# A change to a kernel

A Trainium2 kernel in raw Bass. Each change is traced through the code before it is run; then its result is given, and at the end why.

## The inputs

From the reference program:

~~~python
kernel_name = 'mk_seq_postln_d2_jaxref_r8_1966e7'
~~~

The reference program's inputs, by name, type and shape:

~~~text
L0_attn_x: float32 [16, 256, 128]
L0_attn_wq: float32 [128, 128]
L0_attn_wk: float32 [128, 128]
L0_attn_wv: float32 [128, 128]
L0_attn_wo: float32 [128, 128]
L0_ffn_Wfc_s: float32 [128, 512]
L0_ffn_bfc_s: float32 [512]
L0_ffn_Wproj_s: float32 [512, 128]
L0_ffn_bproj_s: float32 [128]
L0_ffn_Wr: float32 [128, 8]
L0_ffn_Wfc: float32 [8, 128, 512]
L0_ffn_bfc: float32 [8, 512]
L0_ffn_Wproj: float32 [8, 512, 128]
L0_ffn_bproj: float32 [8, 128]
L1_attn_Wq: float32 [128, 1024]
L1_attn_bq: float32 [1024]
L1_attn_Wk: float32 [128, 1024]
L1_attn_bk: float32 [1024]
L1_attn_Wv: float32 [128, 1024]
L1_attn_bv: float32 [1024]
L1_attn_Wo: float32 [1024, 128]
L1_attn_bo: float32 [128]
L1_ffn_ln_gamma: float32 [128]
L1_ffn_ln_beta: float32 [128]
L1_ffn_fc1_q: int32 [128, 512]
L1_ffn_fc1_scales: float32 [1, 512]
L1_ffn_fc1_bias: float32 [512]
L1_ffn_fc2_q: int32 [512, 128]
L1_ffn_fc2_scales: float32 [4, 128]
L1_ffn_fc2_bias: float32 [128]
~~~

## The kernel

This version passes the check below. Parts that the changes do not touch are left out, as marked.

~~~python
from contextlib import ExitStack
import numpy as np
import concourse.bass as bass
from concourse import mybir
F32 = mybir.dt.float32
BF16 = mybir.dt.bfloat16
F32R = mybir.dt.float32r
I32 = mybir.dt.int32
ALU = mybir.AluOpType
ACT = mybir.ActivationFunctionType
AX = mybir.AxisListType
P = 128
D = 128
B, S = 16, 256
N = B * S
NT = N // P
TPB = S // P
H0, DK0 = 16, 8
NS = 3
SLOTS = 6
KST = SLOTS * DK0
VW = 32
NE, HID = 8, 512
EXP = NE + 1
HC = HID // P
H1, DH1 = 16, 64
BLK = 512
NBLK = N // BLK
TBK = BLK // P
EPS = 1e-5
BIG = -1e30
UNITS = 12
GRP = 4
HG = 4
GATE_STEPS = 24
class Batch:
    def __init__(self, quad, rem, of=4, total=B):
        self.quad, self.rem, self.of, self.total = quad, rem, of, total
    def plus(self, k):
        r = self.rem + k
        return Batch(self.quad + r // self.of, r % self.of, self.of, self.total)
    def count(self, per, k=0):
        return self.quad * (self.of * per) + (self.rem * per + k)
    def fixed(self):
        return isinstance(self.quad, int)
    def index(self):
        return self.of * self.quad + self.rem if self.fixed() else None
    def valid(self):
        return not self.fixed() or 0 <= self.index() < self.total
def over_blocks(eng, step):
    step(0)
    with eng.Fori(1, NBLK) as n:
        step(n)
    step(NBLK)
def has(n):
    return not isinstance(n, int) or 0 <= n < NBLK
def wait(eng, sem, value):
    if not isinstance(value, int) or value > 0:
        eng.wait_ge(sem, value)
def over_sequences(eng, first, step):
    for b in range(first, 2):
        step(Batch(b // 4, b % 4))
    loops = (B - 4) // 4
    with eng.Fori(0, loops) as i:
        for r in range(4):
            step(Batch(i, 2 + r).plus(0))
    for b in range(2 + 4 * loops, B + 1):
        step(Batch(b // 4, b % 4))
def over_pairs(eng, step):
    for n in range(-2, 2):
        step(Batch(n // 2, n % 2, 2, NBLK))
    loops = (NBLK - 4) // 2
    with eng.Fori(0, loops) as i:
        for k in range(2, 4):
            step(Batch(i, 0, 2, NBLK).plus(k))
    for n in range(2 + 2 * loops, NBLK + 1):
        step(Batch(n // 2, n % 2, 2, NBLK))
def expert(k):
    return (k + 1) % EXP
def build(nc, t):
    ctx = ExitStack()
    with ctx:
        def sb(name, shape, dt=F32):
            return ctx.enter_context(nc.sbuf_tensor(name, shape, dt))
        def sem(name):
            return ctx.enter_context(nc.semaphore(name))
        bank = [ctx.enter_context(nc.psum_tensor(f"bank{i}", [P, 512], F32)) for i in range(8)]
        X = sb("X", [P, NT, D])
        XT = sb("XT", [P, N])
# ... lines 90 to 98 left out
        a0 = sb("a0", [P, 6, D])
        rope = sb("rope", [P, 2, S])
        identf = sb("identf", [P, P])
        identb = sb("identb", [P, P], BF16)
        maskb = sb("maskb", [P, P], BF16)
        oneh = sb("oneh", [P, H0, P], BF16)
        dtab = sb("dtab", [P, S])
        rank = sb("rank", [P, NE])
        wr = sb("wr", [P, NE])
        arenaA = sb("arenaA", [P, 8192])
        arenaB = sb("arenaB", [P, 6144])
        ET = sb("ET", [P, UNITS, 512])
        arenaC = sb("arenaC", [P, 2 * TPB * H1 * DH1])
        Vc = arenaC[:, :].rearrange("p (r t h d) -> p r t h d", r=2, t=TPB, h=H1)
        def carve(arena):
            at = [0]
            def piece(words, dt=F32):
                at[0] += words
                ap = arena[:, at[0] - words:at[0]]
                return ap if dt is F32 else ap.bitcast(dt)
            return piece
        pieceC, pieceB = carve(arenaC), carve(arenaB)
        piece2 = carve(arenaA)
        gate = piece2(NT * 32).rearrange("p (n e) -> p n e", e=32)
        gateT = piece2(NBLK * P).rearrange("p (n t) -> p n t", t=P)
        probs, ge, wt, sel1, sel2, prb2 = (piece2(NT * NE).rearrange("p (n e) -> p n e", e=NE) for _ in range(6))
        gmax, gsum, grec, top1, top2, wmax, wmax2, tsum, trec = (piece2(NT) for _ in range(9))
        hid = arenaB[:, :].rearrange("p (r c t) -> p r c t", r=3, c=HC)
        gb = piece2(TBK * EXP).rearrange("p (n e) -> p n e", e=EXP)
        gTb = piece2(P)
        b2 = piece2(TBK * D).rearrange("p (i d) -> p i d", d=D)
        QK = arenaA[:, :].rearrange("p (r k c t) -> p r k c t", r=2, k=2, c=8)
        pieceB3 = carve(arenaB)
        attT = pieceB3(8 * S).rearrange("p (c t) -> p c t", c=8)
        num = pieceB3(8 * S).rearrange("p (c t) -> p c t", c=8)
        den3, rec3 = pieceB3(S), pieceB3(S)
        PRODUCTS = ((0, 0), (0, 1), (1, 0))
        spread = pieceB3(8 * P).rearrange("p (c n) -> p c n", c=8)
        def unit3(j):
            half, k = divmod(j, 6)
            u = k // 2
            return half, k % 2, u, range(4 * half, 4 * half + 4) if u == 2 else range(4 * half + 2 * u, 4 * half + 2 * u + 2)
        def weights3(pair, odd, k):
            half, q = divmod(pair, 4)
            if k == 0:
                return ET[:, 6 * half + 2 * (q // 2) + odd, (q % 2) * S:(q % 2 + 1) * S]
            return ET[:, 6 * half + 4 + odd, q * P:(q + 1) * P]
        den_step = sem("den_step")
        spread_ready = sem("spread_ready")
        ones3 = sb("ones3", [P, HG, 32])
        pieceB4 = carve(arenaB)
        hT = pieceB4(2 * BLK).rearrange("p (r t) -> p r t", r=2)
        yT = pieceB4(2 * HC * BLK).rearrange("p (r c t) -> p r c t", r=2, c=HC)
        xn2 = pieceB4(BLK).rearrange("p (t d) -> p t d", d=D)
        f1 = sb("f1", [P, HID])
        f2 = sb("f2", [P, HC, D])
# ... lines 155 to 161 left out
        fd = pieceC4(2 * HID).rearrange("p (a n) -> p a n", a=2)
        pieceD4 = carve(arenaC)
        base4 = pieceD4(2 * BLK).rearrange("p (r t d) -> p r t d", r=2, d=D)
        yo = pieceD4(BLK).rearrange("p (t d) -> p t d", d=D)
        half_bias = pieceD4(D)
        bst4 = sb("bst4", [P, TBK, 6])
        mv4 = sb("mv4", [P, TBK, 2])
        veps4 = sb("veps4", [P, TBK])
        rstd4 = sb("rstd4", [P, TBK])
        stack = arenaA[:, :].bitcast(BF16).rearrange("p (r k h t) -> p r k h t", r=4, k=2, h=8)
        xb = pieceC(2 * S).rearrange("p (r t) -> p r t", r=2)
        ropet = pieceC(4 * S).rearrange("p (k a t) -> p k a t", k=2, a=2)
        qk = pieceC(2 * S).rearrange("p (k t) -> p k t", k=2)
        rem1 = pieceC(2 * S).rearrange("p (k t) -> p k t", k=2)
        parts = pieceC(NS * S, BF16).rearrange("p (s k t) -> p s k t", s=NS, k=2)
        V0 = pieceB(4 * TPB * H0 * VW).rearrange("p (r t h d) -> p r t h d", r=4, t=TPB, h=H0)
        av0 = pieceB(2 * 512).rearrange("p (a n) -> p a n", a=2)
        nm = sb("nm", [P, TPB, H0])
        nmr = sb("nmr", [P, TPB, H0])
# ... lines 181 to 185 left out
        yres = sb("yres", [P, TBK, D])
        bst = sb("bst", [P, TBK, 6])
        mv = sb("mv", [P, TBK, 2])
        veps = sb("veps", [P, TBK])
        rstd = sb("rstd", [P, TBK])
        mhalf = sb("mhalf", [P, TBK])
        epsc = sb("epsc", [P, TBK])
        beat = sb("beat", [P, UNITS + 1])
        xn = sb("xn", [P, TBK, D])
        with ExitStack() as stage2:
            w1 = stage2.enter_context(nc.sbuf_tensor("w1", [P, EXP, HID], F32))
            w2 = stage2.enter_context(nc.sbuf_tensor("w2", [P, EXP, HC, D], F32))
        wide = H1 * DH1
        wqkv0 = sb("wqkv0", [P, 3, wide], F32R)
        spread_r = sb("spread_r", [P, 8, P], F32R)
        wqkv = [wqkv0, sb("wqkv1", [P, 3, wide], F32R)]
        xt3 = sb("xt3", [P, 2, 2, S], F32R)
        recs = sb("recs", [P, 2, S], F32R)
        scr = nc.dram_tensor("scr", (2, 2, NS, DK0, H0, S), BF16).ap()
        a0_in = sem("a0_in")
        rope_in = sem("rope_in")
        w_in = sem("w_in")
        wr_in = sem("wr_in")
        x_in = sem("x_in")
        xb_in = [sem("xb_in0"), sem("xb_in1")]
        w1_in = sem("w1_in")
        w3_in = sem("w3_in")
        w4_in = sem("w4_in")
# ... lines 214 to 222 left out
        max_ready = sem("max_ready")
# ... lines 224 to 227 left out
        sc_ready = sem("sc_ready")
        exp_done = sem("exp_done")
        sel_done = sem("sel_done")
        av_ready = sem("av_ready")
# ... lines 232 to 243 left out
        xT_copied = sem("xT_copied")
# ... lines 245 to 252 left out
        up_ready = sem("up_ready")
        gelu_done = sem("gelu_done")
        down_ready = sem("down_ready")
        acc_done = sem("acc_done")
        ln2_step = sem("ln2_step")
        rstd2_step = sem("rstd2_step")
        xn2_done = sem("xn2_done")
        xn2_kept = sem("xn2_kept")
        xT2_ready = sem("xT2_ready")
        xT2_copied = sem("xT2_copied")
        xt3_done = sem("xt3_done")
        w_coarse = sem("w_coarse")
        w_fine = sem("w_fine")
        ones_step = sem("ones_step")
        p3_ready = sem("p3_ready")
        relu_done = sem("relu_done")
        v3_done = sem("v3_done")
        s3_ready = sem("s3_ready")
        s3_taken = sem("s3_taken")
        num_ready = sem("num_ready")
        num_copied = sem("num_copied")
        att3_done = sem("att3_done")
# ... lines 275 to 279 left out
        deq_step = sem("deq_step")
# ... lines 281 to 295 left out
        def _(sp):
            def load_block(b):
                if not b.valid():
                    return
                wait(sp, proj_done, b.plus(-2).count(3, 3) if not b.fixed() or b.index() >= 2 else 0)
                at = b.count(S)
                src = t["xT"][:, at:at + S] if b.fixed() else t["xT"][:, bass.ds(at, S)]
                sp.dma_start(xb[:, b.rem % 2, :], src).then_inc(xb_in[b.rem % 2], 16)
# ... lines 304 to 353 left out
            def store(n):
                if has(n):
                    sp.wait_ge(xo_done, n + 1)
                    out = t["out"].rearrange("(n p) d -> p n d", p=P)
                    out = out[:, n * TBK:(n + 1) * TBK, :] if isinstance(n, int) else out[:, bass.ds(n * TBK, TBK), :]
                    sp.dma_start(out, xn[:, :, :]).then_inc(out_done, 16)
# ... lines 360 to 362 left out
        def _(pe):
            def head_rows(h):
                lo = 64 * (h // 8)
                return slice(lo, lo + KST), h % 8
# ... lines 367 to 451 left out
            def transpose_max(b):
                pe.wait_ge(nm_step, b.count(5, 5))
                wait(pe, ln_step, b.count(5, -9))
                if b.fixed():
                    wait(pe, v_copied, min(b.index() + 2, B))
                ps = bank[6][:, 0:S // 2].bitcast(BF16)
                for i in range(TPB):
                    last = nc.tensor.transpose(ps[:, i * P:(i + 1) * P],
                                               nmp[:, i].rearrange("p a s h -> p (a s h)"), identb[:, :])
                last.then_inc(nmt_ready, 1)
            def transpose_att(b):
                pe.wait_ge(att_done, b.count(2, 2))
                for i in range(TPB):
                    last = nc.tensor.transpose(bank[7][:, i * P:(i + 1) * P], att0[:, i, :], identf[:, :])
                last.then_inc(attT_ready, 1)
            def out_project(b):
                pe.wait_ge(attT_copied, b.count(1, 1))
                for i in range(TPB):
                    last = nc.tensor.matmul(bank[6][:, i * D:(i + 1) * D], attT0[:, i * P:(i + 1) * P], a0[:, 5, :],
                                            start=True, stop=True)
                last.then_inc(wo_ready, 1)
            def transpose_norm(b):
                pe.wait_ge(xn_done, b.count(1, 1))
                for i in range(TPB):
                    last = nc.tensor.transpose(bank[7][:, i * P:(i + 1) * P], xn[:, i, :], identf[:, :])
                last.then_inc(xT_ready, 1)
            def route(first, end):
                for i in range(first, end):
                    last = nc.tensor.matmul(bank[2][:, i * NE:(i + 1) * NE], XT[:, i * P:(i + 1) * P], wr[:, :],
                                            start=True, stop=True)
                return last
# ... lines 483 to 485 left out
                def scores(n):
                    for _ in range(n):
                        if now.valid():
                            score_unit(now, done["s"])
                        done["s"] += 1
                def maxima(n):
                    for _ in range(n):
                        if nxt.valid():
                            max_unit(nxt, done["m"])
                        done["m"] += 1
# ... lines 496 to 540 left out
            over_sequences(pe, -2, step)
            pe.wait_ge(xT_copied, B)
            pe.wait_ge(exp_done, B * UNITS)
            pe.wait_ge(max_taken, B * UNITS)
            pe.wait_ge(av_copied, 2 * B)
            pe.wait_ge(ln_step, 5 * B)
            route(NT - TPB, NT).then_inc(route_ready, 1)
            pe.wait_ge(w1_in, (2 + 2 * EXP) * 16)
            pe.wait_ge(gate_step, 4)
            def transpose_gates(half):
                if half == 0:
                    pe.wait_ge(gate_step, GATE_STEPS)
                wait(pe, gateT_copied, half)
                for i in range(4):
                    n = 4 * half + i
                    last = nc.tensor.transpose(bank[7][:, i * P:(i + 1) * P], gate[:, n * TBK:(n + 1) * TBK, :]
                                               .rearrange("p n e -> p (n e)"), identf[:, :])
                last.then_inc(gateT_ready, 1)
            def up(n, e):
                x = XT[:, n * BLK:(n + 1) * BLK] if isinstance(n, int) else XT[:, bass.ds(n * BLK, BLK)]
                for c in range(HC):
                    wait(pe, gelu_done, n * (EXP * HC) + (e * HC + c - 3))
                    nc.tensor.matmul(bank[c][:, :], w1[:, expert(e), c * P:(c + 1) * P], x, start=True, stop=True).then_inc(up_ready, 1)
            def down(n, e):
                pe.wait_ge(gelu_done, n * (EXP * HC) + (e * HC + HC))
                wait(pe, acc_done, n * EXP + (e - 2))
                ps = bank[4 + e % 3]
                if e == EXP - 1:
                    pe.wait_ge(gTb_done, n + 1)
                for i in range(TBK):
                    out = ps[:, i * D:(i + 1) * D]
                    if e == EXP - 1:
                        nc.tensor.matmul(out, gTb[:, :], b2[:, i, :], start=True, stop=False, skip_group_check=True)
                    for c in range(HC):
                        last = nc.tensor.matmul(out, hid[:, e % 3, c, i * P:(i + 1) * P], w2[:, expert(e), c, :],
                                                start=(e < EXP - 1 and c == 0), stop=(c == HC - 1), skip_group_check=True)
                last.then_inc(down_ready, 1)
            def transpose_block(n):
                pe.wait_ge(xn2_done, n + 1)
                wait(pe, xT2_copied, n)
                for i in range(TBK):
                    last = nc.tensor.transpose(bank[7][:, i * P:(i + 1) * P], xn[:, i, :], identf[:, :])
                last.then_inc(xT2_ready, 1)
            def moe(n):
                if has(n):
                    up(n, 0)
                for e in range(1, EXP):
                    if has(n):
                        up(n, e)
                    if isinstance(n, int) and n == 0 and e in (3, 4):
                        transpose_gates(e - 3)
                    if e == 3 and has(n - 1):
                        transpose_block(n - 1)
                    if has(n):
                        down(n, e - 1)
                if has(n):
                    down(n, EXP - 1)
            over_blocks(pe, moe)
            pe.wait_ge(xT2_copied, NBLK)
            pe.wait_ge(acc_done, NBLK * EXP)
            pe.wait_ge(w3_in, 14 * 16)
            pe.wait_ge(w_coarse, 4)
# ... lines 603 to 659 left out
            def spread3(b, v):
                if v == 0:
                    pe.wait_ge(den_step, b.count(7, 7))
                    wait(pe, ln3_step, b.count(6, -5))
                wait(pe, att3_done, b.count(HG, v - 1))
                for i in range(2):
                    for part in range(2):
                        last = nc.tensor.matmul(bank[6 + v % 2][:, i * S:(i + 1) * S],
                                                spread_r[:, 2 * v + i, :], recs[:, part, :],
                                                start=(part == 0), stop=(part == 1))
                last.then_inc(spread_ready, 1)
            def out_project3(b):
                pe.wait_ge(att3_done, b.count(HG, HG))
                for i in range(TPB):
                    for c in range(8):
                        last = nc.tensor.matmul(bank[6][:, i * D:(i + 1) * D], attT[:, c, i * P:(i + 1) * P],
                                                wo[:, c, :], start=(c == 0), stop=(c == 7), skip_group_check=True)
                last.then_inc(o3_ready, 1)
# ... lines 678 to 695 left out
            def transpose4(n):
                pe.wait_ge(h_done, n.count(1, 1))
                wait(pe, hT_copied, n.count(1))
                for i in range(TBK):
                    last = nc.tensor.transpose(bank[7][:, i * P:(i + 1) * P], xn2[:, i, :], identf[:, :])
                last.then_inc(hT_ready, 1)
            def up4(n):
                pe.wait_ge(hT_copied, n.count(1, 1))
                for c in range(HC):
                    wait(pe, silu_done, n.count(HC, c - 3))
                    nc.tensor.matmul(bank[c][:, :], f1[:, c * P:(c + 1) * P], hT[:, n.rem, :],
                                     start=True, stop=True).then_inc(up4_ready, 1)
            def down4(n, half):
                if half == 0:
                    pe.wait_ge(silu_done, n.count(HC, HC))
                    wait(pe, z_step, n.count(9, -8))
                for i in (2 * half, 2 * half + 1):
                    for c in range(HC):
                        last = nc.tensor.matmul(bank[4 + n.rem][:, i * D:(i + 1) * D],
                                                yT[:, n.rem, c, i * P:(i + 1) * P], f2[:, c, :],
                                                start=(c == 0), stop=(c == HC - 1))
                if half == 1:
                    last.then_inc(down4_ready, 1)
            def ffn(n):
                nxt, prev = n.plus(1), n.plus(-1)
                if n.valid():
                    up4(n)
                if prev.valid():
                    down4(prev, 0)
                if nxt.valid():
                    transpose4(nxt)
                if prev.valid():
                    down4(prev, 1)
            over_pairs(pe, ffn)
        @block.vector
        def _(dve):
# ... lines 732 to 740 left out
            def pass_on():
                nc.vector.tensor_copy(beat[:, UNITS:UNITS + 1], mhalf[:, 0:1])
            def rotate(b):
                for k in range(2):
                    dve.wait_ge(proj_done, b.count(3, k + 1))
                    nc.vector.tensor_tensor(ropet[:, k], bank[6 + k][:, :].rearrange("p (a t) -> p a t", a=2),
                                            rope[:, :, :], op=ALU.mult).then_inc(rope_read, 1)
                dve.wait_ge(rope_read, b.count(2, 2))
                wait(dve, part_step, b.count(3, 0))
                nc.vector.tensor_tensor(qk[:, :, :], ropet[:, :, 0, :], ropet[:, :, 1, :], op=ALU.add).then_inc(rope_step, 1)
                dve.wait_ge(rope_step, b.count(1, 1))
                wait(dve, scr_out, b.count(96, 0))
                nc.vector.tensor_copy(parts[:, 0], qk[:, :, :]).then_inc(part1, 1)
            def take_max(b, j):
                g, u = divmod(j, 3)
                dve.wait_ge(max_ready, b.count(UNITS, j + 1))
                if j == 0:
                    wait(dve, nm_step, b.count(5, 0))
                if u == 0:
                    out, keys = nm[:, 0, 4 * g:4 * g + 4], P
                else:
                    out, keys = nm[:, 1, 4 * g + 2 * u - 2:4 * g + 2 * u], S
                nc.vector.tensor_reduce(out, bank[2 + j % 2][:, :].rearrange("p (h k) -> p h k", k=keys),
                                        axis=AX.X, op=ALU.max, negate=True).then_inc(max_taken, 1)
# ... lines 765 to 777 left out
            def normalise(b, a):
                dve.wait_ge(avT_ready, b.count(2, a + 1))
                av = bank[7 - a][:, :].rearrange("p (n d) -> p n d", d=VW)
                nc.vector.reciprocal(rden[:, a], av[:, :, DK0:DK0 + 1]).then_inc(rden_done, 1)
                dve.wait_ge(rden_done, b.count(2, a + 1))
                if a == 0:
                    wait(dve, attT_ready, b.count(1, 0))
                half = att0[:, :, a * D // 2:(a + 1) * D // 2].rearrange("p t (h d) -> p t h d", d=DK0)
                nc.vector.tensor_tensor(half, av[:, :, 0:DK0].rearrange("p (t h) d -> p t h d", t=TPB),
                                        rden[:, a].rearrange("p (t h) d -> p t h d", t=TPB)
                                        .to_broadcast([P, TPB, H0 // 2, DK0]), op=ALU.mult).then_inc(att_done, 1)
# ... lines 789 to 803 left out
            def apply_norm(b):
                dve.wait_ge(rstd_step, b.count(2, 2))
                wait(dve, xT_ready, b.count(1, 0))
                wait(dve, xn_kept, b.count(1, 0))
                for i in range(TPB):
                    last = nc.vector.tensor_scalar(xn[:, i, :], yres[:, i, :], mv[:, i, 0:1], rstd[:, i:i + 1],
                                                   ALU.subtract, ALU.mult)
                last.then_inc(xn_done, 1)
# ... lines 812 to 829 left out
            def gated(ins):
                steps[0] += 1
                ins.then_inc(gate_step, 1)
                dve.wait_ge(gate_step, steps[0])
            def every(ap):
                return ap.rearrange("p (n o) -> p n o", o=1).to_broadcast([P, NT, NE])
# ... lines 836 to 861 left out
            def block_of(n):
                return X[:, n * TBK:(n + 1) * TBK, :] if isinstance(n, int) else X[:, bass.ds(n * TBK, TBK), :]
# ... lines 864 to 885 left out
            def moe(n):
                if not has(n):
                    return
                wait(dve, acc_done, n * EXP)
                g = gate[:, n * TBK:(n + 1) * TBK, 0:EXP] if isinstance(n, int) else gate[:, bass.ds(n * TBK, TBK), 0:EXP]
                nc.vector.tensor_copy(gb[:, :, :], g).then_inc(gb_done, 1)
                dve.wait_ge(gb_done, n + 1)
                for e in range(EXP):
                    accumulate(n, e)
                dve.wait_ge(acc_done, n * EXP + EXP)
                for i in range(TBK):
                    nc.vector.bn_stats(bst[:, i, :], yres[:, i, :]).then_inc(ln2_step, 1)
                dve.wait_ge(ln2_step, n * 8 + 4)
                pass_on()
                for i in range(TBK):
                    nc.vector.bn_aggr(mv[:, i, :], bst[:, i, :]).then_inc(ln2_step, 1)
                dve.wait_ge(rstd2_step, n * 2 + 2)
                wait(dve, xT2_ready, n)
                wait(dve, xn2_kept, n)
                for i in range(TBK):
                    last = nc.vector.tensor_scalar(xn[:, i, :], yres[:, i, :], mv[:, i, 0:1], rstd[:, i:i + 1],
                                                   ALU.subtract, ALU.mult)
                last.then_inc(xn2_done, 1)
            dve.wait_ge(xn_kept, B)
            over_blocks(dve, moe)
            dve.wait_ge(w3_in, 14 * 16)
            dve.wait_ge(deq_step, 4)
            dve.wait_ge(xn2_kept, NBLK)
            dve.wait_ge(down_ready, NBLK * EXP)
            for k, w in enumerate((wq, wk, wv)):
                dve.wait_ge(w_coarse, k + 1)
                nc.vector.tensor_tensor(wqkv[1][:, k, :], w[:, :], wqkv[0][:, k, :].bitcast(F32),
                                        op=ALU.subtract).then_inc(w_fine, 1)
            def add_bias3(b, u):
                dve.wait_ge(p3_ready, b.count(UNITS, u + 9))
                if u == 0:
                    wait(dve, num_ready, b.count(8, -8))
                i, half = divmod(u, 2)
                out = Vc[:, b.rem % 2, i, half * 8:(half + 1) * 8, :].rearrange("p h d -> p (h d)")
                nc.vector.tensor_tensor(out, bank[u % 2][:, :], bv[:, half * 512:(half + 1) * 512],
                                        op=ALU.add).then_inc(v3_done, 1)
            def weight3(b, j):
                dve.wait_ge(s3_ready, b.count(UNITS, j + 1))
                half, odd, u, pairs = unit3(j)
                if j % 6 == 0:
                    wait(dve, num_ready, b.count(8, 4 * half - 4))
                if u == 2:
                    shape, tab = [P, 4, P], dtab[:, 0:P]
                else:
                    shape, tab = [P, 2, S], dtab[:, :]
                nc.vector.tensor_tensor(ET[:, j, :].rearrange("p (h q) -> p h q", h=shape[1]),
                                        bank[2 + j % 2][:, :].rearrange("p (h q) -> p h q", h=shape[1]),
                                        tab[:, None, :].to_broadcast(shape), op=ALU.mult).then_inc(s3_taken, 1)
            def divide3(b, g):
                dve.wait_ge(num_copied, b.count(HG, g + 1))
                dve.wait_ge(spread_ready, b.count(HG, g + 1))
                if g == 0:
                    wait(dve, o3_ready, b.count(1, 0))
                nc.vector.tensor_tensor(attT[:, 2 * g:2 * g + 2, :].rearrange("p c t -> p (c t)"),
                                        num[:, 2 * g:2 * g + 2, :].rearrange("p c t -> p (c t)"), bank[6 + g % 2][:, :],
                                        op=ALU.mult).then_inc(att3_done, 1)
            def invert3(b, half):
# ... lines 948 to 954 left out
                dve.wait_ge(den_step, b.count(7, 3 * half + 2))
                nc.vector.tensor_copy(recs[:, 0, q], rec3[:, q]).then_inc(den_step, 1)
                dve.wait_ge(den_step, b.count(7, 3 * half + 3))
                nc.vector.tensor_tensor(recs[:, 1, q], rec3[:, q], recs[:, 0, q].bitcast(F32),
                                        op=ALU.subtract).then_inc(den_step, 1)
            def residual3(b):
                dve.wait_ge(o3_ready, b.count(1, 1))
# ... lines 962 to 964 left out
                nc.vector.tensor_tensor(yres[:, 0:TPB, :], bank[6][:, 0:TPB * D].rearrange("p (t d) -> p t d", d=D),
                                        x, op=ALU.add).then_inc(ln3_step, 1)
                dve.wait_ge(ln3_step, b.count(6, 1))
                nc.vector.tensor_tensor(yres[:, 0:TPB, :], yres[:, 0:TPB, :],
                                        bo[:, None, :].to_broadcast([P, TPB, D]), op=ALU.add).then_inc(ln3_step, 1)
                dve.wait_ge(ln3_step, b.count(6, 2))
                for i in range(TPB):
# ... lines 972 to 976 left out
            def apply3(b):
                dve.wait_ge(rstd3_step, b.count(2, 2))
                at = b.count(TPB)
                for i in range(TPB):
                    x = X[:, at + i, :] if b.fixed() else X[:, bass.ds(at + i, 1), :].rearrange("p o d -> p (o d)")
                    last = nc.vector.tensor_scalar(x, yres[:, i, :], mv[:, i, 0:1], rstd[:, i:i + 1],
                                                   ALU.subtract, ALU.mult)
                last.then_inc(xn3_done, 1)
# ... lines 985 to 1004 left out
            def tile4(n, i):
                at = n.count(TBK, i)
                return X[:, at, :] if n.fixed() else X[:, bass.ds(at, 1), :].rearrange("p o d -> p (o d)")
            def moments(n):
                wait(dve, h_done, n.count(1))
                for i in range(TBK):
                    nc.vector.bn_stats(bst4[:, i, :], tile4(n, i)).then_inc(pre_step, 1)
                dve.wait_ge(pre_step, n.count(8, 4))
                pass_on()
                for i in range(TBK):
                    nc.vector.bn_aggr(mv4[:, i, :], bst4[:, i, :]).then_inc(pre_step, 1)
            def apply_pre(n):
                dve.wait_ge(prstd_step, n.count(2, 2))
                wait(dve, hT_ready, n.count(1))
                for i in range(TBK):
                    last = nc.vector.tensor_scalar(xn2[:, i, :], tile4(n, i), mv4[:, i, 0:1], rstd4[:, i:i + 1],
                                                   ALU.subtract, ALU.mult)
                last.then_inc(h_done, 1)
# ... lines 1023 to 1035 left out
            def apply_last(n):
                dve.wait_ge(rstd4_step, n.count(2, 2))
                wait(dve, out_done, n.count(16))
                for i in range(TBK):
                    last = nc.vector.tensor_scalar(xn[:, i, :], yo[:, i, :], mv[:, i, 0:1], rstd[:, i:i + 1],
                                                   ALU.subtract, ALU.mult)
                last.then_inc(xo_done, 1)
            def ffn(n):
                nxt2, prev = n.plus(2), n.plus(-1)
                if prev.valid():
                    residual4(prev)
                if nxt2.valid():
                    moments(nxt2)
                if prev.valid():
                    apply_last(prev)
                if nxt2.valid():
                    apply_pre(nxt2)
            over_pairs(dve, ffn)
        @block.scalar
        def _(act):
            def load_later(b):
                part = {-1: 0, 0: 1, 1: 2, 14: 3, 15: 4}.get(b.index() if b.fixed() else None)
                if part is None:
                    return
                if part == 0:
                    act.dma_start(b1[:, :, :], t["b1"]).then_inc(w1_in, 16)
                for e in range(2 * part, min(2 * part + 2, EXP)):
                    act.dma_start(w1[:, e, :], t["w1s"] if e == 0 else t["w1"][e - 1]).then_inc(w1_in, 16)
                    act.dma_start(w2[:, e], (t["w2s"] if e == 0 else t["w2"][e - 1])
                                  .rearrange("(c p) n -> p c n", p=P)).then_inc(w1_in, 16)
            def exponentials(b, j):
                act.wait_ge(sc_ready, b.count(UNITS, j + 1))
                if j % 3 == 0:
                    wait(act, av_ready, b.count(4, j // 3 - 3))
                nc.scalar.activation(ET[:, j, :], bank[j % 2][:, :], ACT.Exp, scale=DK0 ** -0.5).then_inc(exp_done, 1)
            def copy_values(b):
                act.wait_ge(proj_done, b.count(3, 3))
                wait(act, av_ready, b.count(4, -12))
                nc.scalar.activation(V0[:, b.rem, :, :, 0:DK0],
                                     bank[6][:, 0:TPB * D].rearrange("p (t h d) -> p t h d", t=TPB, d=DK0),
                                     ACT.Copy).then_inc(v_copied, 1)
            def copy_av(b, a):
                act.wait_ge(av_ready, b.count(4, 2 * a + 2))
                wait(act, avT_ready, b.count(2, a - 1))
                nc.scalar.activation(av0[:, a], bank[4 + a][:, :], ACT.Copy).then_inc(av_copied, 1)
            def second_part(b):
                act.wait_ge(part_step, b.count(3, 1))
                nc.scalar.activation(parts[:, 1], rem1[:, :, :], ACT.Copy).then_inc(part_step, 1)
            def copy_att(b):
                act.wait_ge(attT_ready, b.count(1, 1))
                wait(act, wo_ready, b.count(1, 0))
                nc.scalar.activation(attT0[:, :], bank[7][:, 0:S], ACT.Copy).then_inc(attT_copied, 1)
            def copy_tokens(b):
                act.wait_ge(xT_ready, b.count(1, 1))
                at = b.count(S)
                x = XT[:, at:at + S] if b.fixed() else XT[:, bass.ds(at, S)]
                nc.scalar.activation(x, bank[7][:, 0:S], ACT.Copy).then_inc(xT_copied, 1)
            def copy_max(b):
                act.wait_ge(nmt_ready, b.count(1, 1))
                nc.scalar.activation(nmt[:, :], bank[6][:, 0:S // 2].bitcast(BF16), ACT.Copy).then_inc(nmt_copied, 1)
            def step(b):
                nxt, nxt2, prev = b.plus(1), b.plus(2), b.plus(-1)
# ... lines 1098 to 1108 left out
                    if j == 1 and prev.valid():
                        copy_av(prev, 1)
                    if j == 9 and b.valid():
                        copy_av(b, 0)
                if nxt.valid():
                    copy_max(nxt)
                load_later(b)
            act.wait_ge(consts, 1)
            over_sequences(act, -2, step)
            act.wait_ge(gate_step, 4)
            nc.scalar.activation(prb2, probs, ACT.Exp).then_inc(gate_exp, 1)
            def moe(n):
                for e in range(EXP):
                    if has(n):
                        for c in range(HC):
                            act.wait_ge(up_ready, n * (EXP * HC) + (e * HC + c + 1))
                            if c == 0:
                                wait(act, down_ready, n * EXP + (e - 2))
                            nc.scalar.activation(hid[:, e % 3, c, :], bank[c][:, :], ACT.Gelu_apprx_tanh,
                                                 bias=b1[:, expert(e), c:c + 1]).then_inc(gelu_done, 1)
                    if isinstance(n, int) and n == 0 and e in (3, 4):
                        half = e - 3
                        act.wait_ge(gateT_ready, half + 1)
                        nc.scalar.activation(gateT[:, 4 * half:4 * half + 4, :].rearrange("p n t -> p (n t)"),
                                             bank[7][:, :], ACT.Copy).then_inc(gateT_copied, 1)
                    if e == 3 and has(n - 1):
                        act.wait_ge(xT2_ready, n)
                        m = n - 1
                        x = XT[:, m * BLK:(m + 1) * BLK] if isinstance(m, int) else XT[:, bass.ds(m * BLK, BLK)]
                        nc.scalar.activation(x, bank[7][:, :], ACT.Copy).then_inc(xT2_copied, 1)
            over_blocks(act, moe)
            act.wait_ge(w3_in, 14 * 16)
            act.wait_ge(up_ready, NBLK * EXP * HC)
            for k, w in enumerate((wq, wk, wv)):
                nc.scalar.activation(wqkv[0][:, k, :], w[:, :], ACT.Copy).then_inc(w_coarse, 1)
            act.wait_ge(down_ready, NBLK * EXP)
            nc.scalar.activation(spread_r[:, :, :], spread, ACT.Copy).then_inc(w_coarse, 1)
            def cosformer(b):
                nxt, prev = b.plus(1), b.plus(-1)
                def copy_num(b, g):
                    act.wait_ge(num_ready, b.count(8, 2 * g + 2))
                    wait(act, att3_done, b.count(HG, g - 3))
                    nc.scalar.activation(num[:, 2 * g:2 * g + 2, :].rearrange("p c t -> p (c t)"), bank[4][:, :], ACT.Copy).then_inc(num_copied, 1)
                for j in range(UNITS):
                    if j < 8 and nxt.valid():
                        act.wait_ge(p3_ready, nxt.count(UNITS, j + 1))
                        if j == 0:
                            wait(act, s3_ready, nxt.count(UNITS, -UNITS))
# ... lines 1157 to 1180 left out
        def _(pool):
            zero = pool.to_reg(0.0)
            def split(b):
                pool.wait_ge(part1, b.count(1, 1))
                nc.gpsimd.tensor_tensor(rem1[:, :, :], qk[:, :, :], parts[:, 0], op=ALU.subtract).then_inc(part_step, 1)
                pool.wait_ge(part_step, b.count(3, 2))
                nc.gpsimd.tensor_tensor(parts[:, 2], rem1[:, :, :], parts[:, 1], op=ALU.subtract).then_inc(part_step, 1)
            def select(b, j):
                pool.wait_ge(exp_done, b.count(UNITS, j + 1))
                nc.gpsimd.tensor_tensor(beat[:, j:j + 1], mhalf[:, 0:1], mhalf[:, 0:1], op=ALU.add)
                if j % 3 == 2:
                    e, n = ET[:, j, :].rearrange("p (h q) -> p h q", q=P), 4
                else:
                    e, n = ET[:, j, :].rearrange("p (h q) -> p h q", q=S)[:, :, 0:P], 2
                nc.gpsimd.affine_select(out=e, in_=e, compare_op=ALU.is_ge, fill=zero, base=0,
                                        pattern=[[0, n], [1, P]], channel_multiplier=-1).then_inc(sel_done, 1)
            def deviation(b):
                pool.wait_ge(ln_step, b.count(5, 5))
                nc.gpsimd.tensor_tensor(veps[:, 0:TPB], mv[:, 0:TPB, 1], epsc[:, 0:TPB], op=ALU.add).then_inc(rstd_step, 1)
                pool.wait_ge(rstd_step, b.count(2, 1))
                nc.gpsimd.tensor_tensor(rstd[:, 0:TPB], veps[:, 0:TPB], mhalf[:, 0:TPB], op=ALU.pow).then_inc(rstd_step, 1)
            def keep(b):
                pool.wait_ge(xn_done, b.count(1, 1))
                at = b.count(TPB)
                x = X[:, at:at + TPB, :] if b.fixed() else X[:, bass.ds(at, TPB), :]
                nc.gpsimd.tensor_copy(x, xn[:, 0:TPB, :]).then_inc(xn_kept, 1)
            def step(b):
                nxt2, prev = b.plus(2), b.plus(-1)
                for j in range(UNITS):
                    if b.valid():
                        select(b, j)
                    if j == 3 and nxt2.valid():
                        split(nxt2)
                    if j == 7 and prev.valid():
                        deviation(prev)
                    if j == 10 and prev.valid():
                        keep(prev)
            pool.wait_ge(consts, 1)
            over_sequences(pool, -2, step)
            pool.wait_ge(fq_in, 64)
            for a in range(2):
                nc.gpsimd.tensor_scalar(fd[:, a], fq[:, a], -128.0, None, ALU.add).then_inc(deq_step, 1)
                pool.wait_ge(deq_step, 2 * a + 1)
                w = f1[:, :] if a == 0 else f2[:, :, :].rearrange("p c n -> p (c n)")
                nc.gpsimd.tensor_tensor(w, fd[:, a], fs[:, a], op=ALU.mult).then_inc(deq_step, 1)
            def deviations(ready, at, step_sem, tiles, base, mv=mv, veps=veps, rstd=rstd):
                pool.wait_ge(ready, at)
                nc.gpsimd.tensor_tensor(veps[:, 0:tiles], mv[:, 0:tiles, 1], epsc[:, 0:tiles], op=ALU.add).then_inc(step_sem, 1)
                pool.wait_ge(step_sem, base + 1)
                nc.gpsimd.tensor_tensor(rstd[:, 0:tiles], veps[:, 0:tiles], mhalf[:, 0:tiles], op=ALU.pow).then_inc(step_sem, 1)
            def moe(n):
                if has(n):
                    wait(pool, down_ready, n * EXP)
                    if isinstance(n, int) and n == 0:
                        pool.wait_ge(gateT_copied, 2)
                    g = gateT[:, n, :] if isinstance(n, int) else gateT[:, bass.ds(n, 1), :].rearrange("p o t -> p (o t)")
                    nc.gpsimd.tensor_copy(gTb[:, :], g).then_inc(gTb_done, 1)
                    deviations(ln2_step, n * 8 + 8, rstd2_step, TBK, n * 2)
                    pool.wait_ge(xn2_done, n + 1)
                    x = X[:, n * TBK:(n + 1) * TBK, :] if isinstance(n, int) else X[:, bass.ds(n * TBK, TBK), :]
                    nc.gpsimd.tensor_copy(x, xn[:, :, :]).then_inc(xn2_kept, 1)
            over_blocks(pool, moe)
            pool.wait_ge(xT2_copied, NBLK)
            pool.wait_ge(down_ready, NBLK * EXP)
            def cosformer(b):
                nxt2, prev = b.plus(2), b.plus(-1)
                if nxt2.valid():
                    wait(pool, p3_ready, nxt2.count(UNITS, -UNITS))
                    at = nxt2.count(S)
                    x = XT[:, at:at + S] if nxt2.fixed() else XT[:, bass.ds(at, S)]
                    hi, lo = xt3[:, nxt2.rem % 2, 0, :], xt3[:, nxt2.rem % 2, 1, :]
                    nc.gpsimd.tensor_copy(hi, x).then_inc(xt3_done, 1)
                    pool.wait_ge(xt3_done, nxt2.count(2, 1))
                    nc.gpsimd.tensor_tensor(beat[:, 0:1], mhalf[:, 0:1], mhalf[:, 0:1], op=ALU.add)
                    nc.gpsimd.tensor_tensor(lo, x, hi.bitcast(F32), op=ALU.subtract).then_inc(xt3_done, 1)
                if prev.valid():
                    deviations(ln3_step, prev.count(6, 6), rstd3_step, TPB, prev.count(2, 0))
            over_sequences(pool, -2, cosformer)
            pool.wait_ge(xn3_done, B)
            pool.wait_ge(num_ready, 8 * B)
            nc.gpsimd.tensor_tensor(half_bias[:, :], fb2[:, :], mhalf[:, 0:1].to_broadcast([P, D]), op=ALU.mult).then_inc(bias_step, 1)
            def twice(n):
                at = n.count(TBK)
                x = X[:, at:at + TBK, :] if n.fixed() else X[:, bass.ds(at, TBK), :]
                wait(pool, z_step, n.count(9, -8))
                nc.gpsimd.tensor_tensor(base4[:, n.rem], x, x, op=ALU.add).then_inc(base_step, 1)
                pool.wait_ge(base_step, n.count(2, 1))
                nc.gpsimd.tensor_tensor(base4[:, n.rem], base4[:, n.rem], half_bias[:, None, :].to_broadcast([P, TBK, D]),
                                        op=ALU.subtract).then_inc(base_step, 1)
            def ffn(n):
                nxt2, prev = n.plus(2), n.plus(-1)
                if prev.valid():
                    deviations(z_step, prev.count(9, 9), rstd4_step, TBK, prev.count(2))
                if nxt2.valid():
                    deviations(pre_step, nxt2.count(8, 8), prstd_step, TBK, nxt2.count(2), mv4, veps4, rstd4)
                if n.valid():
                    if n.fixed() and n.index() == 0:
                        pool.wait_ge(bias_step, 1)
                    twice(n)
            over_pairs(pool, ffn)
def constants():
    bf16 = mybir.dt.np(BF16)
    half = DK0 // 2
# ... lines 1284 to 1288 left out
    at = np.arange(P)
# ... lines 1290 to 1307 left out
    b2 = np.zeros((TBK, 32, TBK, D), np.float32)
    for k in range(TBK):
        b2[k, 0, k] = i["L0_ffn_bproj_s"]
# ... lines 1311 to 1322 left out
def kernel(**inputs):
# ... lines 1324 to 1328 left out
    t = {k: nc.dram_tensor(f"in_{k}", v.shape, mybir.dt.from_np(v.dtype), kind="ExternalInput").ap()
         for k, v in given.items()}
    t["out"] = nc.dram_tensor("out", (N, D), F32, kind="ExternalOutput").ap()
# ... lines 1332 to 1335 left out
~~~

## The check

Each version is built for the chip and then run in the instruction-level simulator with its race detector on. The run must end, and the outputs must be finite and agree with the reference within bounds. A version can fail by a data race, a semaphore race, a deadlock, NaN or inf, wrong values, a read of memory that it has not written, or a refusal by the build. The simulator fills memory that was never written with NaN and refuses most reads of bytes that still belong to an earlier tile.

## Change 1, to the kernel above

~~~diff
--- before.py
+++ after.py
@@ -33,6 +33,7 @@
 GRP = 4
 HG = 4
 GATE_STEPS = 24
+ARENA2 = -(-(NT * 32 + NBLK * P + 6 * NT * NE + 9 * NT + TBK * EXP + P + TBK * D) // 64) * 64
 class Batch:
     def __init__(self, quad, rem, of=4, total=B):
         self.quad, self.rem, self.of, self.total = quad, rem, of, total
@@ -105,9 +106,7 @@
         dtab = sb("dtab", [P, S])
         rank = sb("rank", [P, NE])
         wr = sb("wr", [P, NE])
-        arenaA = sb("arenaA", [P, 8192])
         arenaB = sb("arenaB", [P, 6144])
-        ET = sb("ET", [P, UNITS, 512])
         arenaC = sb("arenaC", [P, 2 * TPB * H1 * DH1])
         Vc = arenaC[:, :].rearrange("p (r t h d) -> p r t h d", r=2, t=TPB, h=H1)
         def carve(arena):
@@ -118,16 +117,6 @@
                 return ap if dt is F32 else ap.bitcast(dt)
             return piece
         pieceC, pieceB = carve(arenaC), carve(arenaB)
-        piece2 = carve(arenaA)
-        gate = piece2(NT * 32).rearrange("p (n e) -> p n e", e=32)
-        gateT = piece2(NBLK * P).rearrange("p (n t) -> p n t", t=P)
-        probs, ge, wt, sel1, sel2, prb2 = (piece2(NT * NE).rearrange("p (n e) -> p n e", e=NE) for _ in range(6))
-        gmax, gsum, grec, top1, top2, wmax, wmax2, tsum, trec = (piece2(NT) for _ in range(9))
-        hid = arenaB[:, :].rearrange("p (r c t) -> p r c t", r=3, c=HC)
-        gb = piece2(TBK * EXP).rearrange("p (n e) -> p n e", e=EXP)
-        gTb = piece2(P)
-        b2 = piece2(TBK * D).rearrange("p (i d) -> p i d", d=D)
-        QK = arenaA[:, :].rearrange("p (r k c t) -> p r k c t", r=2, k=2, c=8)
         pieceB3 = carve(arenaB)
         attT = pieceB3(8 * S).rearrange("p (c t) -> p c t", c=8)
         num = pieceB3(8 * S).rearrange("p (c t) -> p c t", c=8)
@@ -141,8 +130,8 @@
         def weights3(pair, odd, k):
             half, q = divmod(pair, 4)
             if k == 0:
-                return ET[:, 6 * half + 2 * (q // 2) + odd, (q % 2) * S:(q % 2 + 1) * S]
-            return ET[:, 6 * half + 4 + odd, q * P:(q + 1) * P]
+                return ET3[:, 6 * half + 2 * (q // 2) + odd, (q % 2) * S:(q % 2 + 1) * S]
+            return ET3[:, 6 * half + 4 + odd, q * P:(q + 1) * P]
         den_step = sem("den_step")
         spread_ready = sem("spread_ready")
         ones3 = sb("ones3", [P, HG, 32])
@@ -168,7 +157,6 @@
         mv4 = sb("mv4", [P, TBK, 2])
         veps4 = sb("veps4", [P, TBK])
         rstd4 = sb("rstd4", [P, TBK])
-        stack = arenaA[:, :].bitcast(BF16).rearrange("p (r k h t) -> p r k h t", r=4, k=2, h=8)
         xb = pieceC(2 * S).rearrange("p (r t) -> p r t", r=2)
         ropet = pieceC(4 * S).rearrange("p (k a t) -> p k a t", k=2, a=2)
         qk = pieceC(2 * S).rearrange("p (k t) -> p k t", k=2)
@@ -192,15 +180,41 @@
         epsc = sb("epsc", [P, TBK])
         beat = sb("beat", [P, UNITS + 1])
         xn = sb("xn", [P, TBK, D])
+        with ExitStack() as stage1:
+            def sb1(name, shape, dt=F32):
+                return stage1.enter_context(nc.sbuf_tensor(name, shape, dt))
+            arenaA = sb1("arenaA", [P, 8192])
+            ET = sb1("ET", [P, UNITS, 512])
+            w1 = sb1("w1", [P, EXP, HID])
         with ExitStack() as stage2:
-            w1 = stage2.enter_context(nc.sbuf_tensor("w1", [P, EXP, HID], F32))
-            w2 = stage2.enter_context(nc.sbuf_tensor("w2", [P, EXP, HC, D], F32))
+            def sb2(name, shape, dt=F32):
+                return stage2.enter_context(nc.sbuf_tensor(name, shape, dt))
+            arena2 = sb2("arena2", [P, ARENA2])
+            xp = sb2("xp", [P, 2, BLK], F32R)
+            w1_coarse = sb2("w1_coarse", [P, EXP, HID], F32R)
+            sb2("unused", [P, 8192 + UNITS * 512 - ARENA2 - 2 * BLK - EXP * HID])
+            w1_fine = sb2("w1_fine", [P, EXP, HID], F32R)
+            w2 = sb2("w2", [P, EXP, HC, D])
+        w1p = (w1_coarse, w1_fine)
+        arenaA3 = sb("arenaA3", [P, 8192])
+        ET3 = sb("ET3", [P, UNITS, 512])
         wide = H1 * DH1
         wqkv0 = sb("wqkv0", [P, 3, wide], F32R)
         spread_r = sb("spread_r", [P, 8, P], F32R)
         wqkv = [wqkv0, sb("wqkv1", [P, 3, wide], F32R)]
         xt3 = sb("xt3", [P, 2, 2, S], F32R)
         recs = sb("recs", [P, 2, S], F32R)
+        piece2 = carve(arena2)
+        gate = piece2(NT * 32).rearrange("p (n e) -> p n e", e=32)
+        gateT = piece2(NBLK * P).rearrange("p (n t) -> p n t", t=P)
+        probs, ge, wt, sel1, sel2, prb2 = (piece2(NT * NE).rearrange("p (n e) -> p n e", e=NE) for _ in range(6))
+        gmax, gsum, grec, top1, top2, wmax, wmax2, tsum, trec = (piece2(NT) for _ in range(9))
+        hid = arenaB[:, :].rearrange("p (r c t) -> p r c t", r=3, c=HC)
+        gb = piece2(TBK * EXP).rearrange("p (n e) -> p n e", e=EXP)
+        gTb = piece2(P)
+        b2 = piece2(TBK * D).rearrange("p (i d) -> p i d", d=D)
+        QK = arenaA3[:, :].rearrange("p (r k c t) -> p r k c t", r=2, k=2, c=8)
+        stack = arenaA[:, :].bitcast(BF16).rearrange("p (r k h t) -> p r k h t", r=4, k=2, h=8)
         scr = nc.dram_tensor("scr", (2, 2, NS, DK0, H0, S), BF16).ap()
         a0_in = sem("a0_in")
         rope_in = sem("rope_in")
@@ -262,6 +276,8 @@
         xT2_copied = sem("xT2_copied")
         xt3_done = sem("xt3_done")
         w_coarse = sem("w_coarse")
+        w1_split = sem("w1_split")
+        xp_done = sem("xp_done")
         w_fine = sem("w_fine")
         ones_step = sem("ones_step")
         p3_ready = sem("p3_ready")
@@ -557,10 +573,16 @@
                                                .rearrange("p n e -> p (n e)"), identf[:, :])
                 last.then_inc(gateT_ready, 1)
             def up(n, e):
-                x = XT[:, n * BLK:(n + 1) * BLK] if isinstance(n, int) else XT[:, bass.ds(n * BLK, BLK)]
+                if e == 0:
+                    pe.wait_ge(xp_done, 2 * n + 2)
+                if isinstance(n, int) and n == 0:
+                    pe.wait_ge(w1_split, EXP + e + 1)
                 for c in range(HC):
                     wait(pe, gelu_done, n * (EXP * HC) + (e * HC + c - 3))
-                    nc.tensor.matmul(bank[c][:, :], w1[:, expert(e), c * P:(c + 1) * P], x, start=True, stop=True).then_inc(up_ready, 1)
+                    for k, (v, u) in enumerate(PRODUCTS):
+                        last = nc.tensor.matmul(bank[c][:, :], w1p[v][:, expert(e), c * P:(c + 1) * P], xp[:, u, :],
+                                                start=(k == 0), stop=(k == 2))
+                    last.then_inc(up_ready, 1)
             def down(n, e):
                 pe.wait_ge(gelu_done, n * (EXP * HC) + (e * HC + HC))
                 wait(pe, acc_done, n * EXP + (e - 2))
@@ -933,7 +955,7 @@
                     shape, tab = [P, 4, P], dtab[:, 0:P]
                 else:
                     shape, tab = [P, 2, S], dtab[:, :]
-                nc.vector.tensor_tensor(ET[:, j, :].rearrange("p (h q) -> p h q", h=shape[1]),
+                nc.vector.tensor_tensor(ET3[:, j, :].rearrange("p (h q) -> p h q", h=shape[1]),
                                         bank[2 + j % 2][:, :].rearrange("p (h q) -> p h q", h=shape[1]),
                                         tab[:, None, :].to_broadcast(shape), op=ALU.mult).then_inc(s3_taken, 1)
             def divide3(b, g):
@@ -1115,6 +1137,12 @@
                 load_later(b)
             act.wait_ge(consts, 1)
             over_sequences(act, -2, step)
+            act.wait_ge(max_ready, UNITS * B)
+            act.wait_ge(av_ready, 4 * B)
+            act.wait_ge(w1_in, (2 + 2 * EXP) * 16)
+            for k in range(EXP):
+                e = expert(k)
+                nc.scalar.activation(w1_coarse[:, e, :], w1[:, e, :], ACT.Copy).then_inc(w1_split, 1)
             act.wait_ge(gate_step, 4)
             nc.scalar.activation(prb2, probs, ACT.Exp).then_inc(gate_exp, 1)
             def moe(n):
@@ -1217,6 +1245,23 @@
                         keep(prev)
             pool.wait_ge(consts, 1)
             over_sequences(pool, -2, step)
+            def split_block(n):
+                wait(pool, up_ready, n * (EXP * HC))
+                nc.gpsimd.tensor_tensor(beat[:, 0:1], mhalf[:, 0:1], mhalf[:, 0:1], op=ALU.add)
+                x = XT[:, n * BLK:(n + 1) * BLK] if isinstance(n, int) else XT[:, bass.ds(n * BLK, BLK)]
+                nc.gpsimd.tensor_copy(xp[:, 0, :], x).then_inc(xp_done, 1)
+                pool.wait_ge(xp_done, 2 * n + 1)
+                nc.gpsimd.tensor_tensor(beat[:, 1:2], mhalf[:, 0:1], mhalf[:, 0:1], op=ALU.add)
+                nc.gpsimd.tensor_tensor(xp[:, 1, :], x, xp[:, 0, :].bitcast(F32), op=ALU.subtract).then_inc(xp_done, 1)
+            pool.wait_ge(sc_ready, UNITS * B)
+            pool.wait_ge(max_ready, UNITS * B)
+            pool.wait_ge(xT_copied, B)
+            split_block(0)
+            for k in range(EXP):
+                e = expert(k)
+                pool.wait_ge(w1_split, EXP + k)
+                nc.gpsimd.tensor_tensor(w1_fine[:, e, :], w1[:, e, :], w1_coarse[:, e, :].bitcast(F32),
+                                        op=ALU.subtract).then_inc(w1_split, 1)
             pool.wait_ge(fq_in, 64)
             for a in range(2):
                 nc.gpsimd.tensor_scalar(fd[:, a], fq[:, a], -128.0, None, ALU.add).then_inc(deq_step, 1)
@@ -1229,16 +1274,20 @@
                 pool.wait_ge(step_sem, base + 1)
                 nc.gpsimd.tensor_tensor(rstd[:, 0:tiles], veps[:, 0:tiles], mhalf[:, 0:tiles], op=ALU.pow).then_inc(step_sem, 1)
             def moe(n):
+                if has(n) and not (isinstance(n, int) and n == 0):
+                    split_block(n)
+                if has(n - 1):
+                    deviations(ln2_step, n * 8, rstd2_step, TBK, n * 2 - 2)
+                    pool.wait_ge(xn2_done, n)
+                    at = (n - 1) * TBK
+                    x = X[:, at:at + TBK, :] if isinstance(n, int) else X[:, bass.ds(at, TBK), :]
+                    nc.gpsimd.tensor_copy(x, xn[:, :, :]).then_inc(xn2_kept, 1)
                 if has(n):
                     wait(pool, down_ready, n * EXP)
                     if isinstance(n, int) and n == 0:
                         pool.wait_ge(gateT_copied, 2)
                     g = gateT[:, n, :] if isinstance(n, int) else gateT[:, bass.ds(n, 1), :].rearrange("p o t -> p (o t)")
                     nc.gpsimd.tensor_copy(gTb[:, :], g).then_inc(gTb_done, 1)
-                    deviations(ln2_step, n * 8 + 8, rstd2_step, TBK, n * 2)
-                    pool.wait_ge(xn2_done, n + 1)
-                    x = X[:, n * TBK:(n + 1) * TBK, :] if isinstance(n, int) else X[:, bass.ds(n * TBK, TBK), :]
-                    nc.gpsimd.tensor_copy(x, xn[:, :, :]).then_inc(xn2_kept, 1)
             over_blocks(pool, moe)
             pool.wait_ge(xT2_copied, NBLK)
             pool.wait_ge(down_ready, NBLK * EXP)
~~~

### Trace

1. Hunks in order.
 - `ARENA2`: a new word count.
 - `arenaA`, `ET`, the `piece2` views, `QK` and `stack` leave their early place.
 - `weights3` and `weight3` now use `ET3`.
 - New scopes: stage1 holds `arenaA`, `ET`, `w1`. Stage2 holds `arena2`, `xp`, `w1_coarse`, `unused`, `w1_fine`, `w2`. After both come `arenaA3` and `ET3`, then the old `wqkv0`, `spread_r`, `wqkv1`, `xt3`, `recs`.
 - New semaphores `w1_split` and `xp_done`.
 - PE `up`: three F32R products into `bank[0..3]`, with new waits.
 - ACT: 9 copies into `w1_coarse` before `prb2`.
 - Pool: `split_block` and 9 subtractions into `w1_fine`; `moe` handles block n-1's deviation and keep inside trip n.

2. Sizes in words.
 - `ARENA2`: 1024 + 1024 + 1728 + 288 + 36 + 128 + 512 = 4740, rounded to 4800.
 - `unused`: 8192 + 6144 - 4800 - 1024 - 4608 = 3904, positive.
 - Stage1 offsets: `arenaA` 0..8192, `ET` 8192..14336, `w1` 14336..18944.
 - Stage2 offsets: `arena2` 0..4800, `xp` 4800..5824, `w1_coarse` 5824..10432, `unused` ..14336, `w1_fine` 14336..18944, `w2` 18944..23552.
 - After: `arenaA3` 0..8192, `ET3` ..14336, `wqkv0` ..17408, `spread_r` ..18432, `wqkv1` ..21504, `xt3` ..22528, `recs` ..23040.
 - The peak was 8192 + 6144 + 9216 = 23552 and is still 23552, so there is no growth. Every size is a multiple of 128 bytes, so `w1_fine` sits exactly on `w1`.

3. Are moved names used before definition? `weights3`, `weight3` and the engine functions are closures called later. `carve`, `arenaB` and `NE` precede the new place. Lines 90 to 98, 155 to 161 and 181 to 185 are left out and not guessed at.

4. `arena2` carves in the old order from the same base as `arenaA`, so each `piece2` view covers the same `stack` words as before. The old waits for `gate`, `probs` and `b2` still fit. `b2` ends at 4740, below `xp`.

5. Does `xp` overwrite live `stack` words? `split_block(0)` follows `pool.wait_ge(sc_ready, UNITS * B)` and `pool.wait_ge(max_ready, UNITS * B)`, both 192, the last score and maximum matmuls. `score_unit` and `max_unit` bodies are left out, but their units are what these semaphores count. XT is covered by `pool.wait_ge(xT_copied, B)`, 16, so all eight XT blocks are written.

6. Does `w1_coarse` overwrite live words? It covers `stack` from 5824 and `ET` units 0 to 4. ACT waits `max_ready` 192 and `av_ready` 64. Its last `exponentials(15, 11)` already waited `sc_ready` 192. `av_ready` 64 is the last value matmul group of batch 15, the reader of `ET`; the wait of that group on `sel_done` is in the left-out `weigh_values`. Nothing printed leaves a reader behind.

7. Is `w1` loaded before ACT reads it? `act.wait_ge(w1_in, (2 + 2 * EXP) * 16)` is 320. `load_later` issues `b1` plus experts 0,1 / 2,3 / 4,5 / 6,7 / 8 at b = -1, 0, 1, 14, 15: 19 DMAs, all before this wait in ACT's own order. The twentieth, presumably `b2`, is issued in left-out lines. PE already waited for the same 320 before its first `up`. By the Trainium skill a DMA's data has landed only at its full count, and 320 is the full total, so partial completions cannot meet it.

8. `w1_split`: ACT adds 9. Pool k=0 waits 9, reachable only by all nine ACT copies since Pool has added none. k=4 waits 13, k=8 waits 17. PE `up(0, e)` waits `EXP + e + 1`: 10 at e=0, 18 at e=8. Both sides use `expert(e)`, so the e-th wait covers the right expert. Values above 9 come from Pool alone. No second set of increments can meet any wait.

9. In-place subtraction: Pool reads `w1[:, e, :]` and writes the same words as `w1_fine`. ACT's read of `w1[e]` completed at count 9. Each element lands where it was read, and the Trainium skill gives each core its own 16 partitions, so no other core reads them. PE never reads `w1` any more.

10. `xp_done`: 2 per block, Pool only. Pool waits 2n+1 before using the coarse half; PE waits 2n+2. Block 0: 1 and 2; block 4: 9 and 10; block 7: 15 and 16. Overwrite for n≥1 waits `up_ready` at 36n. `up_ready` now increments only on `last` of three, so still 36 per block, and PE matmuls complete in program order. ACT's `gelu` wait counts stay valid.

11. Can ACT overwrite XT block n-1 while Pool reads it? The write waits `xT2_ready` n, which follows PE `up(n-1, ...)`, which waited `xp_done` 2n, set after Pool's second read. Closed by `pe.wait_ge(xp_done, 2 * n + 2)`.

12. Operand legality. `w1p` is [128,128] F32R, `xp[:, u, :]` is [128,512] F32R, and the output is 512 fp32, one bank. `w1_coarse` is written F32R by ACT (like `wqkv0`), `w1_fine` and `xp` F32R by Pool (like `xt3`). No Pool operand is in PSUM. `start=(k == 0)` opens each bank's only group. `bank[c]` waits `gelu_done` e·4+c-3, the reader of its previous content. Products hi·hi, hi·lo, lo·hi drop only lo·lo, which is tiny.

13. Pool `moe` reordered. n=0: no split, `has(-1)` false, `gTb` for block 0. Register n in 1..7: split, deviation at `ln2_step` 8n, base 2n-2, keep after `xn2_done` n, then `gTb`. n=8: only block 7's deviation and keep, `at` = 28. With m = n-1 these equal the removed values 8m+8, 2m, m+1.

14. Is there a cycle? Trip n: the split needs `up_ready` 36n, hence PE's ups of block n-1. Those run past `transpose_block(n-2)` at e=3, which needs `xn2_done` n-1, supplied through Pool's deviation in trip n-1, already past. `down(n-1, 8)` needs `gTb_done` n, also issued in trip n-1. Then DVE finishes block n-1, its `ln2_step` reaches 8n, Pool keeps, and `gTb(n)` needs `down_ready` 9n. PE meanwhile does `up(n, 0..3)`, since `xp_done` 2n+2 came first in the trip. DVE's `xn2_kept` n is met in trip n before block n's normalisation. For n=0, `gateT_copied` 2 needs only `up(0, 0..4)` and `gate_step`; Pool's fine splits precede. ACT reaches `prb2` after nine copies that wait on nothing later. No cycle appears.

15. `rstd` and `veps` reuse: Pool's write for block n-1 follows `xn2_done` n-1 from the previous trip's keep, so DVE has finished reading. `beat[:, 0:1]` and `beat[:, 1:2]` are Pool-only; DVE's `pass_on` uses column 12.

16. Stage 3 overlay: `wqkv0` over `w1_fine` follows `up_ready` 288. `spread_r` and `wqkv1` follow `down_ready` 72, which PE reaches after every `up`. `QK` over `xp` and `w1_coarse` is fed by projections issued after all ups, and `ET3` is written after `s3_ready`. The late dequantisation on Pool still precedes DVE's `deq_step` 4.

17. Weighing: no fault found. The riskiest new access is ACT's `w1_coarse` write over `stack` and `ET`, closed by `act.wait_ge(av_ready, 4 * B)` with `max_ready` 192. What remains open is left-out code: the issue condition of the `b2` load, and any unseen use of these arenas. The forecast is a pass.

Verdict before the run: it passes the check (chance of passing: 85 in 100).

### Result

The version passed the check.

## Why change 1 passed

A near version failed with a data race:

~~~text
RaceCondition: Single-core race (core 0)
READ(w2) without proper synchronization with prior op WRITE(f1) which is Pool instruction #484, but this READ is only synchronized with Pool instructions through #482.
Prior Instruction I-9950 :  PL TensorTensor wait:S[deq_step]>=1 out=[dt.float32@f1_set:[[512, 128], [1, 512]]] in=[dt.float32@arenaC_set+2048:[[4096, 128], [1, 512]], dt.float32@arenaC_set+1024:[[4096, 128], [1, 512]]] op=AluOpType.mult  update:S[deq_step]++1
[cut]
~~~

From that version to this one (the hunks that bear on the fault; 2 others are left out):

~~~diff
--- before.py
+++ after.py
@@ -109,28 +109,4 @@
         arenaB = sb("arenaB", [P, 6144])
         arenaC = sb("arenaC", [P, 2 * TPB * H1 * DH1])
-        with ExitStack() as stage1:
-            def sb1(name, shape, dt=F32):
-                return stage1.enter_context(nc.sbuf_tensor(name, shape, dt))
-            arenaA = sb1("arenaA", [P, 8192])
-            ET = sb1("ET", [P, UNITS, 512])
-            w1 = sb1("w1", [P, EXP, HID])
-        with ExitStack() as stage2:
-            def sb2(name, shape, dt=F32):
-                return stage2.enter_context(nc.sbuf_tensor(name, shape, dt))
-            arena2 = sb2("arena2", [P, ARENA2])
-            xp = sb2("xp", [P, 2, BLK], F32R)
-            w1_coarse = sb2("w1_coarse", [P, EXP, HID], F32R)
-            sb2("unused", [P, 8192 + UNITS * 512 - ARENA2 - 2 * BLK - EXP * HID])
-            w1_fine = sb2("w1_fine", [P, EXP, HID], F32R)
-            w2 = sb2("w2", [P, EXP, HC, D])
-        w1p = (w1_coarse, w1_fine)
-        arenaA3 = sb("arenaA3", [P, 8192])
-        ET3 = sb("ET3", [P, UNITS, 512])
-        wide = H1 * DH1
-        wqkv0 = sb("wqkv0", [P, 3, wide], F32R)
-        spread_r = sb("spread_r", [P, 8, P], F32R)
-        wqkv = [wqkv0, sb("wqkv1", [P, 3, wide], F32R)]
-        xt3 = sb("xt3", [P, 2, 2, S], F32R)
-        recs = sb("recs", [P, 2, S], F32R)
         Vc = arenaC[:, :].rearrange("p (r t h d) -> p r t h d", r=2, t=TPB, h=H1)
         def carve(arena):
@@ -216,4 +181,39 @@
         beat = sb("beat", [P, UNITS + 1])
         xn = sb("xn", [P, TBK, D])
+        with ExitStack() as stage1:
+            def sb1(name, shape, dt=F32):
+                return stage1.enter_context(nc.sbuf_tensor(name, shape, dt))
+            arenaA = sb1("arenaA", [P, 8192])
+            ET = sb1("ET", [P, UNITS, 512])
+            w1 = sb1("w1", [P, EXP, HID])
+        with ExitStack() as stage2:
+            def sb2(name, shape, dt=F32):
+                return stage2.enter_context(nc.sbuf_tensor(name, shape, dt))
+            arena2 = sb2("arena2", [P, ARENA2])
+            xp = sb2("xp", [P, 2, BLK], F32R)
+            w1_coarse = sb2("w1_coarse", [P, EXP, HID], F32R)
+            sb2("unused", [P, 8192 + UNITS * 512 - ARENA2 - 2 * BLK - EXP * HID])
+            w1_fine = sb2("w1_fine", [P, EXP, HID], F32R)
+            w2 = sb2("w2", [P, EXP, HC, D])
+        w1p = (w1_coarse, w1_fine)
+        arenaA3 = sb("arenaA3", [P, 8192])
+        ET3 = sb("ET3", [P, UNITS, 512])
+        wide = H1 * DH1
+        wqkv0 = sb("wqkv0", [P, 3, wide], F32R)
+        spread_r = sb("spread_r", [P, 8, P], F32R)
+        wqkv = [wqkv0, sb("wqkv1", [P, 3, wide], F32R)]
+        xt3 = sb("xt3", [P, 2, 2, S], F32R)
+        recs = sb("recs", [P, 2, S], F32R)
+        piece2 = carve(arena2)
+        gate = piece2(NT * 32).rearrange("p (n e) -> p n e", e=32)
+        gateT = piece2(NBLK * P).rearrange("p (n t) -> p n t", t=P)
+        probs, ge, wt, sel1, sel2, prb2 = (piece2(NT * NE).rearrange("p (n e) -> p n e", e=NE) for _ in range(6))
+        gmax, gsum, grec, top1, top2, wmax, wmax2, tsum, trec = (piece2(NT) for _ in range(9))
+        hid = arenaB[:, :].rearrange("p (r c t) -> p r c t", r=3, c=HC)
+        gb = piece2(TBK * EXP).rearrange("p (n e) -> p n e", e=EXP)
+        gTb = piece2(P)
+        b2 = piece2(TBK * D).rearrange("p (i d) -> p i d", d=D)
+        QK = arenaA3[:, :].rearrange("p (r k c t) -> p r k c t", r=2, k=2, c=8)
+        stack = arenaA[:, :].bitcast(BF16).rearrange("p (r k h t) -> p r k h t", r=4, k=2, h=8)
         scr = nc.dram_tensor("scr", (2, 2, NS, DK0, H0, S), BF16).ap()
         a0_in = sem("a0_in")
~~~

The fragile place is where the two scopes stand. Buffers opened after an `ExitStack` closes reuse its bytes; the code relies on this, and the message confirms it. Stage 2 ends at word 23552 of the region, with `w2` at 18944..23552. The buffers that follow, `arenaA3` to `recs`, end at 23040, 512 words short.

Here the scopes follow `xn = sb("xn", [P, TBK, D])`, after `f1` and `ones3`. No printed `sb` comes after `recs`, so only third-stage buffers, guarded by waits such as `act.wait_ge(down_ready, NBLK * EXP)`, reuse those bytes.

The near version opened the scopes right after `arenaC`. `ones3` (128 words) then took 23040..23168 and `f1` took 23168..23680, over `w2` 23168..23552: chunks 1 to 3 of expert index 8. Pool writes `f1` before its `moe` loop, after no wait on `down_ready`, while PE's `down` still reads `w2`. The message names that pair: READ(w2) against WRITE(f1), whose `wait:S[deq_step]>=1` is the first multiplication. The kernel before the change also opened stage 2 after `xn`; that protected `f1` there. On a chip, that overlap would let the Pool write destroy live weights (not run).

The trace in hindsight. Step 2's overlay carried the pass, but no step checked that `f1` and its neighbours precede the scopes.

- Step 2, "1728" and "4740, rounded to 4800": `NE` is 8, so 1536, sum 4548, `ARENA2` 4608; `xp` 4608..5632, `w1_coarse` 5632..10240, `unused` 4096. `w1_fine` stays at 14336.
- Step 4, "`b2` ends at 4740": 4548.
- Step 6, "from 5824 and `ET` units 0 to 4": from 5632, units 0 to 3.
- Step 14, "needs only `up(0, 0..4)` and `gate_step`": ACT's gelus for e=3 and 4 also wait `down_ready` 1 and 2, and PE issues `down(0, 0..2)` first. No cycle follows.

Steps 5, 6 and 7 leaned on left-out lines; the pass settles the twentieth load and the unseen arena uses for the simulator.

To carry over. When a change moves closed allocation scopes in a kernel like this, list every buffer allocated after them and add up where each lands, since any that lands on the scope's bytes and is written before their last use shares them with live data.
